# Per-sample conditional layers with FiLM, top-two expert routing and rotated adapters

A Trainium2 kernel in raw Bass, and a series of changes to it. Each change is traced through the code, then its result is given.

Sixteen samples of 128 tokens pass through a per-sample expert layer, a FiLM-modulated normalisation, a top-two mixture of experts in two halves, and a final per-sample adapter layer with rotations. The tensor engine runs matmuls and transposes into eight shared PSUM banks, the scalar engine evacuates them with activations, and the vector engine does statistics, routing and combining. The gpsimd queue adds biases, computes reciprocal square roots and issues the row gathers, while the sync queue streams weights and stores expert rows. Token rows go to `h_dram`, are gathered block by block through a 16-slot ring, and return through `y_dram`. Every cross-engine dependency, including each reuse of a bank or ring slot, is ordered by a hand-placed semaphore count.

## The inputs

The reference program's inputs, by name, type and shape:

~~~text
x: float32 [16, 128, 128]
itok_B_0_7: int32 [16]
itok_B_6_14: int32 [16]
condB_theta: float32 [16]
condB_phi: float32 [16]
itok_B_0_15: int32 [16]
L0_cond_Wi: float32 [8, 128, 512]
L0_cond_bi: float32 [8, 512]
L0_cond_Wo: float32 [8, 512, 128]
L0_cond_bo: float32 [8, 128]
L0_cond_gamma: float32 [8, 128]
L0_cond_beta: float32 [8, 128]
L1_cond_ln_g: float32 [128]
L1_cond_ln_b: float32 [128]
L1_cond_subj_emb: float32 [32, 64]
L1_cond_hyp_w1: float32 [64, 128]
L1_cond_hyp_b1: float32 [128]
L1_cond_hyp_w2: float32 [128, 128]
L1_cond_hyp_b2: float32 [128]
L1_cond_sty_w1: float32 [128, 64]
L1_cond_sty_b1: float32 [64]
L1_cond_sty_w2: float32 [64, 256]
L1_cond_sty_b2: float32 [256]
L1_cond_router_w: float32 [128, 8]
L1_cond_exp_w1: float32 [8, 128, 512]
L1_cond_exp_b1: float32 [8, 512]
L1_cond_exp_w2: float32 [8, 512, 128]
L1_cond_exp_b2: float32 [8, 128]
L3_cond_down_W: float32 [32, 128]
L3_cond_down_b: float32 [32]
L3_cond_up_W: float32 [128, 32]
L3_cond_up_b: float32 [128]
L3_cond_expert_W: float32 [16, 32, 32]
L3_cond_expert_b: float32 [16, 32]
L3_cond_domain_emb: float32 [16, 32]
L3_cond_ln_gamma: float32 [128]
L3_cond_ln_beta: float32 [128]
~~~

## The kernel

This version passes the check below. Parts that the changes do not touch are left out, as marked.

~~~python
from contextlib import ExitStack
import concourse.bass as bass
from concourse import mybir
F32 = mybir.dt.float32
BF16 = mybir.dt.bfloat16
I32 = mybir.dt.int32
U32 = mybir.dt.uint32
ALU = mybir.AluOpType
ACT = mybir.ActivationFunctionType
AX = mybir.AxisListType
P = 128
ROUND = 12582912.0
TWO_PI_HI = 6.28125
TWO_PI_LO = 0.0019353071795864769
PI = 3.1415925
def small_layout(sizes):
    at, cols = {}, 0
    for name, width in sizes:
        at[name] = (cols, width)
        cols += width
    return at, cols
def conditional_layers_kernel(nc, x, ids3, l0_wi, l0_wo, l0_rows, small_in, exp_w1, exp_w2, exp_b2,
                              l3_w, l3_rows, out, small_sizes, subjects):
    NB, S, D = x.shape
# ... lines 25 to 27 left out
    NS = subjects
    SE, SH, SM = (at[name][1] for name in ("emb", "hyp_w1", "sty_w1"))
    E3, A, _ = l3_w.shape
    FC = FF // P
    GS = 4
    NG = NB // GS
    GW = GS * D
    TOPK = 2
    HALVES = 2
    HB = NB // HALVES
    HG = NG // HALVES
    KT = TOPK * HB
    BL = (TOPK * HB * S + E1 * (P - 1)) // P
    NBLK = HALVES * BL
    MT = E3 + 2
    W0_SLOTS = 6
    RING, YRING, TRING, WRING = 16, 4, 3, 6
    LEAD = 11
    WARM_START = (4, 3, 4)
    UNITS = [(GS * g, GS) for g in range(HG)] + [(b, 2) for b in range(GS * HG, NB, 2)]
    NU = len(UNITS)
    assert S == P and D == P and GW == 512 and FC * P == 512
    h_dram = [nc.dram_tensor(f"h_rows{h}", (HB * P, D), F32, kind="Internal").ap() for h in range(HALVES)]
    y_dram = [nc.dram_tensor(f"slot_rows{h}", (BL * P, D), F32, kind="Internal").ap() for h in range(HALVES)]
    with ExitStack() as ctx:
        def sb(name, shape, dt=F32):
            return ctx.enter_context(nc.sbuf_tensor(name, shape, dt))
        def sem(name):
            return ctx.enter_context(nc.semaphore(name))
        bank = [ctx.enter_context(nc.psum_tensor(f"bank{i}", [P, 512], F32)) for i in range(8)]
# ... lines 58 to 83 left out
        S_SIGN = col["sign"]
# ... lines 85 to 132 left out
        top_v = sb("top_v", [P, NB, 8])
        top_i = sb("top_i", [P, GS, 8], U32)
        pick = [sb(f"pick{h}", [P, TOPK, E1, HB], BF16) for h in range(HALVES)]
        both = [sb(f"both{h}", [P, E1, HB], BF16) for h in range(HALVES)]
# ... lines 137 to 140 left out
        blk_start = sb("blk_start", [P, E1])
        slot_e = sb("slot_e", [P, TOPK, E1, HB])
        slot = sb("slot", [P, KT])
        slot_i = sb("slot_i", [P, HALVES, KT], I32)
        blk_of = sb("blk_of", [P, KT])
        blk_of_bf = sb("blk_of_bf", [P, KT], BF16)
        in_blk = sb("in_blk", [P, KT])
        hot_in = sb("hot_in", [P, KT, P], BF16)
        hot_blk = sb("hot_blk", [P, KT, 2, BL], BF16)
        rest = sb("rest", [1, 512])
        hot_tmp = sb("hot_tmp", [P, KT, BL], BF16)
        src_p = sb("src_p", [P, BL])
        src_i = sb("src_i", [P, NBLK], I32)
        exp_cmp = sb("exp_cmp", [1, BL, E1])
        exp_f = sb("exp_f", [1, BL])
        exp_i = sb("exp_i", [1, NBLK], I32)
        soft = sb("soft", [P, NB, 8])
        soft_in = sb("soft_in", [P, NB, 8])
        soft_s = sb("soft_s", [P, 4, NB])
# ... lines 160 to 170 left out
        b3 = part("l3_b", E3)
        e3 = part("l3_emb", E3)
        w3 = sb("w3", [A, E3, A])
        c3 = sb("c3", [A, MT])
        bias3 = sb("bias3", [MT, D])
# ... lines 176 to 178 left out
        dw_rot = sb("dw_rot", [P, NB, A])
        dw_tmp = sb("dw_tmp", [P, NB, A])
        zg3 = sb("zg3", [P, 2, GS, D])
        a3 = sb("a3", [A + 1, 2, GW])
        st3 = sb("st3", [P, 2 * GS, 6])
        mv3 = sb("mv3", [P, 2 * GS, 2])
        ve3 = sb("ve3", [P, 2 * GS])
        rs3 = sb("rs3", [P, 2 * GS])
        nmr3 = sb("nmr3", [P, 2 * GS])
        assert NG * TOPK * GS * D <= 2 * W0_SLOTS * FF
        y_in = w0_place[:, 0:NG * TOPK * GS * D].rearrange("p (g k t d) -> p g k t d", g=NG, k=TOPK, t=GS)
        rot = x_sb
        by_sample = lambda t: t[:].rearrange("p i k d -> p (i k) d")
        u_a, z3, zg3, o3 = by_sample(z0), by_sample(zg), by_sample(zg3), by_sample(z1)
        u_b = xbT[:].rearrange("p i (k d) -> p (i k) d", k=GS)
        uT = xT[:].rearrange("p i c -> p (i c)")
        a3 = a3[:].rearrange("p i c -> p (i c)")
        place = lambda u: UNITS[u][0] % (2 * GS)
        unit = lambda u: range(UNITS[u][1])
        there = lambda u: slice(place(u), place(u) + UNITS[u][1])
        wide = lambda u: slice(place(u) * P, (place(u) + UNITS[u][1]) * P)
        earlier = lambda u: next(v for v in range(u - 1, -1, -1)
                                 if place(v) <= place(u) < place(v) + UNITS[v][1]) if UNITS[u][0] >= 2 * GS else None
        samples_to = lambda u: sum(n for _, n in UNITS[:u + 1])
        l_ids = sem("l_ids")
        l_x = [sem(f"l_x{g}") for g in range(NG)]
        l_bo = sem("l_bo")
        l_wi = [sem(f"l_wi{s}") for s in range(W0_SLOTS)]
# ... lines 207 to 274 left out
        v_u3 = sem("v_u3")
        p_uT = sem("p_uT")
        a_uT = sem("a_uT")
        p_dn3 = sem("p_dn3")
        a_gelu3 = sem("a_gelu3")
        p_res3 = sem("p_res3")
        p_up3 = sem("p_up3")
        v_var3 = sem("v_var3")
        g_rstd3 = sem("g_rstd3")
        v_nmr3 = sem("v_nmr3")
        a_z3 = sem("a_z3")
        v_o3 = sem("v_o3")
        class Chain:
            def __init__(self, eng, s):
                self.eng, self.s, self.n = eng, s, 0
            def do(self, ins):
                self.n += 1
                return ins.then_inc(self.s, 1)
            def settle(self):
                self.eng.wait_ge(self.s, self.n)
            def wait_for(self, count):
                self.eng.wait_ge(self.s, count)
        block = ctx.enter_context(nc.Block())
        row = lambda ap: ap.rearrange("(o n) -> o n", o=1)
        x_bank = bank[0]
        up_bank = lambda i: bank[1 + i % 2]
        down_bank = lambda g: bank[3 + g % 2]
        z_bank = lambda g: bank[5] if g % 2 == 0 else bank[0]
        logit_bank, row_bank, inv_bank = bank[6], bank[7], bank[5]
        logits = lambda g, k: (logit_bank, inv_bank)[g % 2][:, k * E1:(k + 1) * E1]
        RANK = HB * E1
        rank_in = logit_bank[:, P:P + RANK]
        rank_all = logit_bank[:, P + RANK:P + 2 * RANK]
        y_bank = lambda n: bank[3 + n % 2][:, 0:D]
        got_bank = lambda n: bank[3 + n % 2][:, P:2 * P]
        m3_bank = (bank[0], bank[7], bank[0], bank[7])
        pro = bank[7]
        q_se, q_h1, q_h2, q_s1, q_ga, q_be, q_bo = (pro[:, NB * i:NB * (i + 1)] for i in range(7))
        q_c3 = pro[0:A, 7 * NB:7 * NB + MT]
        q_bias3 = bank[5][0:MT, 0:D]
        uT_bank = (bank[5], bank[5], bank[5], bank[3], bank[5], bank[3])
        dn3_bank = (bank[6], bank[6], bank[6], bank[4], bank[6], bank[4])
        o3_bank = (bank[7], bank[0], bank[1], bank[2], bank[7], bank[0])
        used_by = lambda banks, u: [v for v in range(u) if banks[v] is banks[u]][-1:]
        @block.sync
        def _(sp):
            sp.dma_start(ids[:].rearrange("p k b -> p (k b)"), row(ids3).to_broadcast([NS, 3 * NB])).then_inc(l_ids, 16)
            sp.wait_ge(l_ids, 16)
            def load_rows0(g):
                for b in range(GS * g, GS * (g + 1)):
                    e = sp.value_load(ids[0:1, 0, b:b + 1], min_val=0, max_val=E0 - 1)
                    sp.dma_start(rows0[:, b].rearrange("p i d -> p (i d)"),
                                 l0_rows[bass.ds(e, 1), 1:3].rearrange("o i d -> o (i d)").to_broadcast([P, 2 * D]))\
                        .then_inc(l_rows0[g], 16)
            for b in range(NB):
# ... lines 330 to 341 left out
                if b == 9:
                    sp.dma_start(w3[:], l3_w.rearrange("e o a -> o e a")).then_inc(l_w3, 16)
                if b == 12:
                    load_rows0(2)
# ... lines 346 to 352 left out
            def load_w1(n):
                e = sp.value_load(exp_i[0:1, n:n + 1], min_val=0, max_val=E1 - 1)
                if n >= WRING:
                    sp.wait_ge(p_u, n - WRING + 1)
                sp.dma_start(w1_now[:, n % WRING, :], exp_w1[bass.ds(e, 1)].rearrange("o d f -> d (o f)"))\
                    .then_inc(l_w1[n % WRING], 16)
            def store_y(n):
                sp.wait_ge(v_y, n + 1)
                m = n % BL
                sp.dma_start(y_dram[n // BL][m * P:(m + 1) * P], y_blk[:, n % YRING, :]).then_inc(st_y[n % YRING], 16)
# ... lines 363 to 380 left out
        def _(pool):
            g_ = nc.gpsimd
            ch = Chain(pool, gc)
            g_.memset(ones_row[:], 1.0).then_inc(k_pool, 1)
            g_.memset(ident[:], 0.0).then_inc(k_pool, 1)
            g_.iota(col_i[:], [[1, P]], base=0, channel_multiplier=0).then_inc(k_pool, 1)
            g_.iota(part_i[:], [[0, 1]], base=0, channel_multiplier=1).then_inc(k_pool, 1)
            pool.wait_ge(k_pool, 4)
            g_.affine_select(out=ident[:], in_=ident[:], compare_op=ALU.not_equal, fill=1.0, base=0,
                             pattern=[[-1, P]], channel_multiplier=1).then_inc(k_pool, 1)
            g_.memset(minus_half[:], -0.5).then_inc(k_pool, 1)
            g_.memset(ones_bf[:], 1.0).then_inc(k_pool, 1)
            g_.memset(behind[:], -1.0).then_inc(k_pool, 1)
            g_.memset(scan_mask[:], 1.0).then_inc(k_pool, 1)
            g_.memset(a3[:], 1.0).then_inc(k_pool, 1)
            pool.wait_ge(k_pool, 10)
            g_.affine_select(out=behind[:], in_=behind[:], compare_op=ALU.is_ge, fill=0.0, base=0,
                             pattern=[[-1, P]], channel_multiplier=1).then_inc(k_pool, 1)
            g_.memset(scan_mask[:, :, 0:1], 0.0).then_inc(k_pool, 1)
            over_tokens = lambda v: v.rearrange("p (b o) -> p b o", o=1).to_broadcast([P, GS, P])
            def add_bo(g):
                pool.wait_ge(a_xT, g + 1)
                if g == 0:
                    pool.wait_ge(v_pro, 1)
                if g >= 2:
                    pool.wait_ge(p_sum, g - 1)
                g_.tensor_tensor(xbT[:, g % 2].rearrange("p (b s) -> p b s", b=GS),
                                 xT[:, g % 2].rearrange("p (b s) -> p b s", b=GS),
                                 over_tokens(bo_cols[:, GS * g:GS * (g + 1)]), ALU.add).then_inc(g_xbo, 1)
            def power(kind, g):
                pool.wait_ge(v_var[kind], g + 1)
                g_.tensor_tensor(rstd[:, kind, g % 2, :], veps[:, kind, g % 2, :], minus_half[:], ALU.pow)\
                    .then_inc(g_rstd[kind], 1)
            def hot_tiles(h):
                pool.wait_ge(v_tmp, h + 1)
                if h > 0:
                    pool.wait_ge(p_inv, h)
                g_.tensor_tensor(hot_blk[:, :, 1, :].rearrange("p (k t) n -> p k t n", k=TOPK),
                                 hot_tmp[:].rearrange("p (k t) n -> p k t n", k=TOPK),
                                 col_bf[:, 0:HB].rearrange("p (o t q) -> p o t q", o=1, q=1)
                                 .to_broadcast([P, TOPK, HB, BL]), ALU.mult).then_inc(g_hot, 1)
            def gather(n):
                if n >= RING:
                    pool.wait_ge(p_gT, n - RING + 1)
                g_.indirect_dma_start(got[:, n % RING, :], None, h_dram[n // BL],
                                      bass.IndirectOffsetOnAxis(ap=src_i[:, n:n + 1], axis=0))\
                    .then_inc(gat[n % RING], 16)
                if n >= 2:
                    pause()
            def pause():
                ch.do(g_.memset(rest[:], 0.0))
                ch.settle()
            def stored(h):
                pool.wait_ge(v_slot, h + 1)
                for i in range(YRING):
                    pool.wait_ge(st_y[i], 16 * len(range(i, (h + 1) * BL, YRING)))
            def fetch_row(u, t, k):
                h, j = t // HB, k * HB + t % HB
                g_.indirect_dma_start(y_in[:, t // GS, k, t % GS, :], None, y_dram[h],
                                      bass.IndirectOffsetOnAxis(ap=slot_i[:, h, j:j + 1], axis=0))\
                    .then_inc(l_y[u], 16)
            def rows_of(u):
                return [(u, t, k) for t in range(UNITS[u][0], UNITS[u][0] + UNITS[u][1]) for k in range(TOPK)]
            def fetch(u):
                for row_ in rows_of(u):
                    fetch_row(*row_)
            def power3(u):
                pool.wait_ge(v_var3, u + 1)
                g_.tensor_tensor(rs3[:, there(u)], ve3[:, there(u)], minus_half[:, 0:UNITS[u][1]], ALU.pow)\
                    .then_inc(g_rstd3, 1)
            add_bo(0)
            add_bo(1)
            power(0, 0)
            add_bo(2)
            power(1, 0)
            power(0, 1)
            power(1, 1)
            power(2, 0)
            add_bo(3)
            power(2, 1)
            power(0, 2)
            hot_tiles(0)
            pool.wait_ge(v_idx, 1)
            pool.wait_ge(st_h[0], 16)
            pool.wait_ge(st_h[1], 16)
            for n in range(BL):
                gather(n)
                if n == 1:
# ... lines 469 to 480 left out
            pool.wait_ge(st_h[2], 16)
            pool.wait_ge(st_h[3], 16)
            for n in range(BL, BL + LEAD):
                gather(n)
            stored(0)
            first_half = rows_of(0) + rows_of(1)
            for i in range(max(len(first_half), BL - LEAD)):
                if i < len(first_half):
                    fetch_row(*first_half[i])
                    pause()
                if BL + LEAD + i < NBLK:
                    gather(BL + LEAD + i)
                if i == 13:
                    power3(0)
            power3(1)
            stored(1)
            fetch(2)
            fetch(3)
            power3(2)
# ... lines 500 to 505 left out
        def _(act):
            a_ = nc.scalar
            def load_x(g):
                act.dma_start(x_sb[:, GS * g:GS * (g + 1), :],
                              x[GS * g:GS * (g + 1)].rearrange("b s d -> s b d")).then_inc(l_x[g], 16)
            def evac_xT(g):
                act.wait_ge(p_xT, g + 1)
                if g >= 2:
                    act.wait_ge(p_up, GS * (g - 1))
                    act.wait_ge(g_xbo, g - 1)
                a_.activation(xT[:, g % 2, :], x_bank[:], ACT.Copy).then_inc(a_xT, 1)
            def film_h(g, first=0, past=GS):
                if first == 0:
                    act.wait_ge(v_film, g + 1)
                    if g >= 2:
                        act.wait_ge(p_rt, g - 1)
                for k in range(first, past):
                    a_.activation(hT[:, g % 2, k * P:(k + 1) * P], z_bank(g)[:, k * P:(k + 1) * P],
                                  ACT.Identity, bias=film[:, g % 2, 1, k:k + 1],
                                  scale=film[:, g % 2, 0, k:k + 1]).then_inc(a_hT, 1)
            def store_rows(g):
                act.wait_ge(p_rt, g + 1)
                if g >= 2:
                    act.wait_ge(st_h[g - 2], 16)
                a_.activation(h_row[:, g % 2], row_bank[:], ACT.Copy).then_inc(a_hrow, 1)
                act.wait_ge(a_hrow, g + 1)
                act.dma_start(h_dram[g // HG].rearrange("(t p) d -> p t d", p=P)
                              [:, GS * (g % HG):GS * (g % HG + 1), :], h_row[:, g % 2])\
                    .then_inc(st_h[g], 16)
            def expert0(b):
                return act.value_load(ids[0:1, 0, b:b + 1], min_val=0, max_val=E0 - 1)
# ... lines 537 to 546 left out
            for b in range(NB):
# ... lines 548 to 550 left out
                for c in range(FC):
                    last = a_.activation(act0[:, b % 2, c, :], up_bank(b)[:, c * P:(c + 1) * P], ACT.Gelu,
                                         bias=cols[:, bass.ds(e * FC + (R_BI + c), 1)])
                last.then_inc(a_gelu, 1)
                if b + 1 < NB:
                    e = expert0(b + 1)
                g, k = divmod(b, GS)
                if k == 1 and g + 1 < NG:
                    evac_xT(g + 1)
                if k == 0 and g + 2 < NG:
                    load_x(g + 2)
                if b == 3:
                    act.dma_start(rows3[:].rearrange("p i d -> p (i d)"),
                                  row(l3_rows.rearrange("i d -> (i d)")).to_broadcast([P, 3 * D]))\
                        .then_inc(l_rows3, 16)
                if b == 8:
                    act.wait_ge(v_soft_in, 1)
                    a_.activation(g_exp[:], g_abs[:], ACT.Exp, scale=-1.0).then_inc(ac, 1)
                    act.wait_ge(ac, 2)
                    a_.activation(g_ln[:], g_exp[:], ACT.Ln, bias=1.0).then_inc(a_soft, 1)
                if b == 11:
                    film_h(0)
                if b == 12:
                    film_h(1)
                if b == 13:
                    store_rows(0)
                if b == 14:
                    store_rows(1)
            def hot_rows(h):
                act.wait_ge(v_tmp, h + 1)
                if h > 0:
                    act.wait_ge(p_inv, h)
                a_.activation(hot_blk[:, :, 0, :], hot_tmp[:], ACT.Identity, scale=part_f[:, 0:1]).then_inc(a_hot, 1)
            act.wait_ge(v_arg, 1)
            a_.activation(trig[:], arg[:], ACT.Sin).then_inc(a_trig, 1)
            hot_rows(0)
            def evac_m3(i):
                act.wait_ge(p_m3, i + 1)
                a_.activation(m3[0:A, GS * i:GS * (i + 1), :], m3_bank[i][0:A, :], ACT.Copy).then_inc(a_m3, 1)
            evac_m3(0)
            evac_m3(1)
            for i in range(E3, MT):
                last = a_.activation(m3[0:A, i, :], uwT, ACT.Copy)
            last.then_inc(a_m3, 1)
            def transposed(n):
                act.wait_ge(p_gT, n + 1)
                if n >= TRING:
                    act.wait_ge(p_u, n - TRING + 1)
                a_.activation(gotT[:, n % TRING, :], got_bank(n), ACT.Copy).then_inc(a_gT, 1)
            def block_expert(n):
                return act.value_load(exp_i[0:1, n:n + 1], min_val=0, max_val=E1 - 1)
            def hidden(n, e):
                act.wait_ge(p_u, n + 1)
                if n >= 2:
                    act.wait_ge(p_y, n - 1)
                for c in range(FC):
                    last = a_.activation(hid[:, n % 2, c, :], up_bank(n)[:, c * P:(c + 1) * P], ACT.Relu,
                                         bias=cols[:, bass.ds(e * FC + (R_B1 + c), 1)])
                last.then_inc(a_hid, 1)
            def evac_uT(u):
                act.wait_ge(p_uT, u + 1)
                if earlier(u) is not None:
                    act.wait_ge(p_res3, earlier(u) + 1)
                a_.activation(uT[:, wide(u)], uT_bank[u][:, 0:UNITS[u][1] * P], ACT.Copy).then_inc(a_uT, 1)
            def gelu3(u):
                act.wait_ge(p_dn3, u + 1)
                if earlier(u) is not None:
                    act.wait_ge(p_up3, earlier(u) + 1)
                a_.activation(a3[0:A, wide(u)], dn3_bank[u][0:A, 0:UNITS[u][1] * P], ACT.Gelu,
                              bias=cols[0:A, R_DB:R_DB + 1]).then_inc(a_gelu3, 1)
# ... lines 621 to 632 left out
            e = block_expert(0)
            for k in range(NBLK):
                hidden(k, e)
                if k + 1 == BL:
                    act.wait_ge(v_exp, 2)
                if k + 1 < NBLK:
                    e = block_expert(k + 1)
                if k + 2 < NBLK:
                    transposed(k + 2)
                if k == 6:
                    film_h(2)
                if k == 7:
                    film_h(3)
                if k == 9:
                    store_rows(2)
                if k == 10:
                    store_rows(3)
                if k == 13:
                    hot_rows(1)
                if k == 15:
                    act.wait_ge(v_smax, 1)
                    a_.activation(soft[:], soft_in[:], ACT.Exp).then_inc(a_sexp, 1)
                if k == 17:
                    a_.activation(warm[:], ones_row[:], ACT.Gelu).then_inc(ac, 1)
                if k == 19:
                    evac_m3(2)
                if k == 20:
                    evac_m3(3)
                if k == 37:
                    evac_uT(0)
                if k == 38:
                    gelu3(0)
                if k == 44:
                    evac_uT(1)
                if k == 45:
                    gelu3(1)
            norm3(0)
# ... lines 670 to 678 left out
        def _(pe):
            t_ = nc.tensor
            def mm(out_, lhsT, rhs, start=True, stop=True):
                return t_.matmul(out_, lhsT, rhs, start=start, stop=stop)
            def keep_warm(n, place, rhs):
                for _ in range(n):
                    mm(place[:, 0:rhs.shape[1]], ident[:], rhs).then_inc(p_warm, 1)
            def x_transposes(g):
                pe.wait_ge(l_x[g], 16)
                if g >= 1:
                    pe.wait_ge(a_xT, g)
                for k in range(GS):
                    last = t_.transpose(x_bank[:, k * P:(k + 1) * P], x_sb[:, GS * g + k, :], ident[:])
                last.then_inc(p_xT, 1)
            def hypernetwork(i):
                if i == 0:
# ... lines 695 to 697 left out
                    mm(q_bo, bo_rows[:], pick_l0[:])
                    mm(q_se[0:SE], emb_sb, pick_subj[:]).then_inc(p_pro, 1)
                else:
                    pe.wait_ge(v_pro, i)
                if i == 1:
                    mm(q_h1[0:SH], hw1, hyp_a[:]).then_inc(p_pro, 1)
                if i == 2:
                    mm(q_h2[0:SH], hw2, hyp_b[:]).then_inc(p_pro, 1)
                if i == 3:
                    mm(q_s1[0:SM], sw1, hyp_c[:]).then_inc(p_pro, 1)
                if i == 4:
                    mm(q_ga, sw2[:, 0:D], hyp_d[:])
                    mm(q_be, sw2[:, D:2 * D], hyp_d[:])
                    mm(q_c3, b3, ident[0:E3, 0:MT], stop=False)
                    mm(q_c3, e3, pick_tab[:], start=False).then_inc(p_pro, 1)
            def up(b):
                pe.wait_ge(a_xT, b // GS + 1)
                pe.wait_ge(l_wi[b % W0_SLOTS], 16 * (b // W0_SLOTS + 1))
                if b >= 2:
                    pe.wait_ge(a_gelu, b - 1)
                for c in range(FC):
                    last = mm(up_bank(b)[:, c * P:(c + 1) * P], wi[:, b % W0_SLOTS, c * P:(c + 1) * P],
                              xT[:, (b // GS) % 2, (b % GS) * P:(b % GS + 1) * P])
                last.then_inc(p_up, 1)
            def down(b):
                g, k = divmod(b, GS)
                ks = slice(k * P, (k + 1) * P)
                pe.wait_ge(a_gelu, b + 1)
                pe.wait_ge(l_wo[b % W0_SLOTS], 16 * (b // W0_SLOTS + 1))
                if k == 0 and g >= 2:
# ... lines 728 to 732 left out
                if k == 0:
                    pe.wait_ge(g_xbo, g + 1)
                last = mm(down_bank(g)[:, ks], xbT[:, g % 2, ks], ident[:], start=False, stop=(k == GS - 1))
                if k == GS - 1:
                    last.then_inc(p_sum, 1)
            def z_transposes(g):
                if g >= 2:
                    pe.wait_ge(a_hT, GS * (g - 1))
                if g == 1:
                    pe.wait_ge(a_xT, NG)
                for k in range(GS):
                    pe.wait_ge(v_z1, GS * g + k + 1)
                    last = t_.transpose(z_bank(g)[:, k * P:(k + 1) * P], z1[:, g % 2, k, :], ident[:])
                last.then_inc(p_zT, 1)
            def route(g):
                if g >= 2:
                    pe.wait_ge(v_top, g - 1)
                if g == 0:
                    pe.wait_ge(v_pro, 5)
                for k in range(GS):
                    pe.wait_ge(a_hT, GS * g + k + 1)
                    last = mm(logits(g, k), hT[:, g % 2, k * P:(k + 1) * P], rw)
                last.then_inc(p_logit, 1)
                if g >= 1:
                    pe.wait_ge(a_hrow, g)
                for k in range(GS):
                    last = t_.transpose(row_bank[:, k * P:(k + 1) * P], hT[:, g % 2, k * P:(k + 1) * P], ident[:])
                last.then_inc(p_rt, 1)
            def rank(h):
                pe.wait_ge(v_top, HG * (h + 1))
                flat = both[h][:].rearrange("p e t -> p (e t)")
                mm(rank_in, behind[:], flat)
                mm(rank_all, ones_bf[:], flat).then_inc(p_rank, 1)
            def inverse(h):
                pe.wait_ge(g_hot, h + 1)
                pe.wait_ge(a_hot, h + 1)
                for j in range(KT):
                    if j % 4 == 0:
                        pe.wait_ge(v_hot, 4 * h + j // 4 + 1)
                    last = mm(inv_bank[:, 0:2 * BL], hot_in[:, j, :],
                              hot_blk[:, j].rearrange("p a n -> p (a n)"), start=(j == 0), stop=(j == KT - 1))
                last.then_inc(p_inv, 1)
# ... lines 775 to 797 left out
                if b == 14:
                    rank(0)
            down(NB - 1)
            pe.wait_ge(v_pro, 5)
            pe.wait_ge(l_rows3, 16)
            mm(q_bias3, c3[:], uwT, stop=False)
            mm(q_bias3, ones_row[:], ub, start=False).then_inc(p_bias, 1)
            pe.wait_ge(v_bias, 1)
            inverse(0)
            def experts3(i):
                if i == 0:
                    pe.wait_ge(l_w3, 16)
                    pe.wait_ge(a_hT, 2 * GS)
                if i == 1:
                    pe.wait_ge(a_hrow, 2)
                if i == 2:
                    pe.wait_ge(a_hT, NG * GS)
                if i == 3:
                    pe.wait_ge(a_hrow, NG)
                for e in range(GS * i, GS * (i + 1)):
                    last = mm(m3_bank[i][0:A, (e % GS) * D:(e % GS + 1) * D], w3[:, e, :], uwT)
                last.then_inc(p_m3, 1)
            experts3(0)
            experts3(1)
            pe.wait_ge(l_w2, 16 * (E1 + 1))
            def rows_T(n):
                pe.wait_ge(gat[n % RING], 16 * (n // RING + 1))
                if n >= 4:
                    pe.wait_ge(v_y, n - 3)
                t_.transpose(got_bank(n), got[:, n % RING, :], ident[:]).then_inc(p_gT, 1)
            def blk_up(n):
                pe.wait_ge(a_gT, n + 1)
                pe.wait_ge(l_w1[n % WRING], 16 * (n // WRING + 1))
                if n >= 2:
                    pe.wait_ge(a_hid, n - 1)
                for c in range(FC):
                    last = mm(up_bank(n)[:, c * P:(c + 1) * P], w1_now[:, n % WRING, c * P:(c + 1) * P],
                              gotT[:, n % TRING, :])
                last.then_inc(p_u, 1)
# ... lines 837 to 846 left out
            def l3_T(u):
                for v in used_by(uT_bank, u):
                    pe.wait_ge(a_uT, v + 1)
                for k in unit(u):
                    pe.wait_ge(v_u3, UNITS[u][0] + k + 1)
                    last = t_.transpose(uT_bank[u][:, k * P:(k + 1) * P], u_b[:, place(u) + k, :], ident[:])
                last.then_inc(p_uT, 1)
# ... lines 854 to 862 left out
            def l3_residual(u):
                for v in used_by(o3_bank, u):
                    pe.wait_ge(a_z3, v + 1)
                for k in unit(u):
                    i = place(u) + k
                    last = mm(o3_bank[u][:, k * P:(k + 1) * P], uT[:, i * P:(i + 1) * P], rot[:, UNITS[u][0] + k, :],
                              start=(k == 0), stop=False)
                last.then_inc(p_res3, 1)
            def l3_up(u):
                b, n = UNITS[u]
                pe.wait_ge(a_gelu3, u + 1)
                for k in unit(u):
                    i = place(u) + k
                    e = pe.value_load(m_idx[0:1, b + k:b + k + 1], min_val=0, max_val=MT - 1)
                    last = mm(o3_bank[u][:, k * P:(k + 1) * P], a3[:, i * P:(i + 1) * P],
                              m3[:, bass.ds(e, 1), :].rearrange("p o d -> p (o d)"), start=False, stop=(k == n - 1))
                last.then_inc(p_up3, 1)
            pe.wait_ge(v_exp, 1)
            pe.wait_ge(a_gelu, NB)
            pe.wait_ge(v_l0, NG)
            rows_T(0)
            rows_T(1)
            for k in range(NBLK + 1):
                if k == BL + 1:
                    pe.wait_ge(v_exp, 2)
                if k >= 1:
                    e = pe.value_load(exp_i[0:1, k - 1:k], min_val=0, max_val=E1 - 1)
                if k < NBLK:
# ... lines 891 to 898 left out
                    z_transposes(3)
                if k == 8:
                    route(2)
                if k == 9:
                    route(3)
                if k == 11:
                    rank(1)
                if k == 16:
                    inverse(1)
                if k == 19:
                    experts3(2)
                if k == 20:
                    experts3(3)
                if k == 37:
                    pe.wait_ge(a_m3, 5)
                    pe.wait_ge(l_m3, 16)
                    pe.wait_ge(v_rot, 1)
                    pe.wait_ge(v_midx, 1)
                    l3_T(0)
                if k == 38:
                    l3_down(0)
                    l3_residual(0)
                if k == 39:
                    l3_up(0)
# ... lines 923 to 935 left out
        def _(dve):
# ... lines 937 to 982 left out
            settle()
            v_.tensor_scalar(arg[:], arg[:], PI, -PI, ALU.min, ALU.max).then_inc(v_arg, 1)
            dve.wait_ge(p_pro, 2)
            v_.tensor_scalar(hyp_b[:], q_h1, cols[:, R_H1:R_H1 + 1], 0.0, ALU.add, ALU.max).then_inc(v_pro, 1)
            dve.wait_ge(p_pro, 3)
            v_.tensor_scalar(hyp_c[:], q_h2, cols[:, R_H2:R_H2 + 1], None, ALU.add).then_inc(v_pro, 1)
# ... lines 989 to 996 left out
            v_.scalar_tensor_tensor(out=g_abs[:], in0=g_pre[:], scalar=-1.0, in1=g_pre[:],
                                    op0=ALU.mult, op1=ALU.max).then_inc(v_soft_in, 1)
            do(v_.tensor_scalar(g_pos[:], g_pre[:], 0.0, 1e-8, ALU.max, ALU.add))
            v_.tensor_tensor(g_sq[:], cols[:, R_LG:R_LG + 1], cols[:, R_LG:R_LG + 1], ALU.mult).then_inc(v_pro, 1)
# ... lines 1001 to 1006 left out
            def film_gain():
                dve.wait_ge(a_soft, 1)
                do(v_.tensor_tensor(film_g[:], g_pos[:], g_ln[:], ALU.add))
                settle()
            def stats(kind, g, src):
                before = ch.n
                for k in range(GS):
                    do(v_.bn_stats(st[:, kind, g % 2, k, :], src(k)))
                for k in range(GS):
                    ch.wait_for(before + k + 1)
                    do(v_.bn_aggr(mv[:, kind, g % 2, k, :], st[:, kind, g % 2, k, :]))
                settle()
            def l0_stats(g):
                dve.wait_ge(p_sum, g + 1)
                stats(0, g, lambda k: down_bank(g)[:, k * P:(k + 1) * P])
                v_.tensor_scalar(veps[:, 0, g % 2, :], mv[:, 0, g % 2, :, 1], 1e-12, None, ALU.add)\
                    .then_inc(v_var[0], 1)
            def l0_centre_scale(g):
                dve.wait_ge(l_rows0[g], 16 * GS)
                for k in range(GS):
                    last = v_.scalar_tensor_tensor(
                        out=z0[:, g % 2, k, :], in0=down_bank(g)[:, k * P:(k + 1) * P],
                        scalar=mv[:, 0, g % 2, k, 0:1], in1=rows0[:, GS * g + k, 0, :],
                        op0=ALU.subtract, op1=ALU.mult)
                last.then_inc(v_l0, 1)
            def l0_spread_shift(g):
                dve.wait_ge(g_rstd[0], g + 1)
                dve.wait_ge(v_l0, g + 1)
                for k in range(GS):
                    do(v_.scalar_tensor_tensor(
                        out=x1[:, GS * g + k, :], in0=z0[:, g % 2, k, :], scalar=rstd[:, 0, g % 2, k:k + 1],
                        in1=rows0[:, GS * g + k, 1, :], op0=ALU.mult, op1=ALU.add))
                settle()
            def l1_stats(g):
                stats(1, g, lambda k: x1[:, GS * g + k, :])
                v_.tensor_scalar(veps[:, 1, g % 2, :], mv[:, 1, g % 2, :, 1], 1e-5, None, ALU.add)\
                    .then_inc(v_var[1], 1)
            def l1_norm(g):
                dve.wait_ge(g_rstd[1], g + 1)
                if g >= 2:
                    dve.wait_ge(p_zT, g - 1)
                for k in range(GS):
                    v_.tensor_scalar(z1[:, g % 2, k, :], x1[:, GS * g + k, :], mv[:, 1, g % 2, k, 0:1],
                                     rstd[:, 1, g % 2, k:k + 1], ALU.subtract, ALU.mult).then_inc(v_z1, 1)
            g_col, b_col = cols[:, R_LG:R_LG + 1], cols[:, R_LB:R_LB + 1]
            def row_stats(g):
# ... lines 1053 to 1056 left out
                if g >= 2:
                    dve.wait_ge(a_hT, GS * (g - 1))
                f = film[:, g % 2]
                do(v_.tensor_scalar(f[:, 2, :], mv[:, 2, g % 2, :, 0], g_col, b_col, ALU.mult, ALU.add))
# ... lines 1061 to 1068 left out
                do(v_.tensor_scalar(f[:, 0, :], f[:, 4, :], g_col, None, ALU.mult))
                do(v_.tensor_tensor(f[:, 5, :], f[:, 4, :], f[:, 3, :], ALU.mult))
                settle()
                v_.tensor_tensor(f[:, 1, :], f[:, 5, :], film_b[:, bs], ALU.add).then_inc(v_film, 1)
            def top2(g):
                dve.wait_ge(p_logit, g + 1)
                h, ts = g // HG, slice(GS * (g % HG), GS * (g % HG + 1))
                before = ch.n
                for k in range(GS):
                    do(v_.max(top_v[:, GS * g + k, :], logits(g, k)))
                for k in range(GS):
                    ch.wait_for(before + k + 1)
                    do(v_.max_index(top_i[:, k, :], top_v[:, GS * g + k, :], logits(g, k)))
                settle()
                for c in range(TOPK):
                    do(v_.tensor_tensor(pick[h][:, c, :, ts],
                                        col_f[:, 0:E1].rearrange("p (e o) -> p e o", o=1).to_broadcast([P, E1, GS]),
                                        top_i[:, :, c].rearrange("p (o t) -> p o t", o=1).to_broadcast([P, E1, GS]),
                                        ALU.is_equal))
                settle()
                v_.tensor_tensor(both[h][:, :, ts], pick[h][:, 0, :, ts], pick[h][:, 1, :, ts], ALU.add)\
                    .then_inc(v_top, 1)
            flat = lambda t: t[:].rearrange("p e t -> p (e t)")
            def count_blocks(h):
                dve.wait_ge(p_rank, h + 1)
# ... lines 1094 to 1134 left out
            def hot_slots(first, past):
                for j in range(first, past):
                    last = v_.tensor_scalar(hot_in[:, j, :], col_bf[:], in_blk[:, j:j + 1], None, ALU.is_equal)
                    if j % 4 == 3:
                        last.then_inc(v_hot, 1)
# ... lines 1140 to 1150 left out
            def sources(h):
                dve.wait_ge(p_inv, h + 1)
                do(v_.tensor_copy(src_p[:], inv_bank[:, 0:BL]))
                settle()
                v_.scalar_tensor_tensor(out=src_i[:, h * BL:(h + 1) * BL], in0=inv_bank[:, BL:2 * BL],
                                        scalar=float(P), in1=src_p[:], op0=ALU.mult, op1=ALU.add).then_inc(v_idx, 1)
# ... lines 1157 to 1182 left out
            def rotations(first, past):
                n = past - first
                do(v_.tensor_tensor(
                    rot[:, first:past, :].rearrange("p b (q j) -> p b q j", j=2),
                    pair_mask[:].rearrange("p (o q r) -> p o q r", o=1, r=1).to_broadcast([P, n, P // 2, 2]),
                    rot_cs[:, :, first:past].rearrange("p j (b o) -> p b o j", o=1).to_broadcast([P, n, P // 2, 2]),
                    ALU.mult))
# ... lines 1190 to 1199 left out
            def add_b2(n, e):
                dve.wait_ge(p_y, n + 1)
                if n >= YRING:
                    dve.wait_ge(st_y[n % YRING], 16 * (n // YRING))
                v_.tensor_tensor(y_blk[:, n % YRING, :], y_bank(n),
                                 b2_tab[:, bass.ds(e, 1), :].rearrange("p o d -> p (o d)"), ALU.add)\
                    .then_inc(v_y, 1)
            def combine(u, ks):
# ... lines 1208 to 1216 left out
                for i, k in enumerate(ks):
                    ch.wait_for(before + i + 1)
                    t = UNITS[u][0] + k
                    v_.scalar_tensor_tensor(out=u_b[:, place(u) + k, :], in0=y_in[:, t // GS, 1, t % GS, :],
                                            scalar=gates[:, 1, t:t + 1], in1=u_a[:, place(u) + k, :],
                                            op0=ALU.mult, op1=ALU.add).then_inc(v_u3, 1)
            def stats3(u):
# ... lines 1224 to 1227 left out
                for k in unit(u):
                    ch.wait_for(before + k + 1)
                    do(v_.bn_aggr(mv3[:, place(u) + k, :], st3[:, place(u) + k, :]))
                settle()
                v_.tensor_scalar(ve3[:, there(u)], mv3[:, there(u), 1], 1e-5, None, ALU.add).then_inc(v_var3, 1)
            def shift_of_norm3(u):
                dve.wait_ge(g_rstd3, u + 1)
                v_.scalar_tensor_tensor(out=nmr3[:, there(u)], in0=mv3[:, there(u), 0], scalar=-1.0,
                                        in1=rs3[:, there(u)], op0=ALU.mult, op1=ALU.mult).then_inc(v_nmr3, 1)
            over_k = lambda v, u: v.rearrange("p (o d) -> p o d", o=1).to_broadcast([P, UNITS[u][1], D])
            def scale_shift3(u):
                dve.wait_ge(a_z3, u + 1)
                do(v_.tensor_tensor(zg3[:, there(u), :], z3[:, there(u), :], over_k(g3, u), ALU.mult))
                settle()
                if earlier(u) is not None:
                    dve.wait_ge(s_out[earlier(u)], 16)
                v_.tensor_tensor(o3[:, there(u), :], zg3[:, there(u), :], over_k(be3, u), ALU.add).then_inc(v_o3, 1)
# ... lines 1245 to 1280 left out
            def b2_of(n):
                return dve.value_load(exp_i[0:1, n:n + 1], min_val=0, max_val=E1 - 1)
# ... lines 1283 to 1349 left out
def kernel(**inputs):
# ... lines 1351 to 1356 left out
    def columns(v):
        v = v.reshape(-1, min(v.shape[-1], P))
        return _np.pad(v.T, ((0, P - v.shape[1]), (0, 0)))
    def down(m):
        return _np.pad(m, ((0, P - m.shape[0]), (0, 0)))
# ... lines 1362 to 1364 left out
    small = [
        ("angle", _np.tile(_np.stack([th, th, ph, ph]), (d // 4, 1))),
        ("sign", _np.tile(_np.array([[-1.0], [1.0]], _np.float32), (d // 2, 1))),
# ... lines 1368 to 1403 left out
    for name, v in laid_out:
        v = _np.ascontiguousarray(v)
        arrays[f"in_{name}"] = v
        args.append(nc.dram_tensor(f"in_{name}", v.shape, _mybir.dt.from_np(v.dtype), kind="ExternalInput").ap())
    args.append(nc.dram_tensor("out_dram", a["x"].shape, _mybir.dt.float32, kind="ExternalOutput").ap())
# ... lines 1409 to 1413 left out
~~~

## The check

Each version is built for the chip and then run in the instruction-level simulator with its race detector on. The run must end, and the outputs must be finite and agree with the reference within bounds. A version can fail by a data race (a PSUM bank conflict among them), a semaphore race, a deadlock, NaN or inf, wrong values, a read of memory that it has not written, or a refusal by the build. The simulator fills memory that was never written with NaN and refuses most reads of bytes that still belong to an earlier tile.

## Change 1, to the kernel above

~~~diff
--- before.py
+++ after.py
@@ -454,9 +454,9 @@
             add_bo(2)
             power(1, 0)
             power(0, 1)
+            add_bo(3)
             power(1, 1)
             power(2, 0)
-            add_bo(3)
             power(2, 1)
             power(0, 2)
             hot_tiles(0)
@@ -487,7 +487,6 @@
             for i in range(max(len(first_half), BL - LEAD)):
                 if i < len(first_half):
                     fetch_row(*first_half[i])
-                    pause()
                 if BL + LEAD + i < NBLK:
                     gather(BL + LEAD + i)
                 if i == 13:
~~~

The change issues `add_bo(3)` on the gpsimd queue before `power(1, 1)` and `power(2, 0)`, and drops the `pause()` after each `fetch_row` in the first-half loop. Two things are to be checked: whether the `a_xT` and `p_sum` counts awaited by `add_bo(3)` are reachable without those two `power` calls, and whether semaphores alone order every `fetch_row` against the writes to `slot_i` and `y_dram`.

`add_bo(3)` waits for `a_xT` of 4 and, through `pool.wait_ge(p_sum, g - 1)`, for `p_sum` of 2. `power(0, 1)`, still ahead of it, waits for the second `v_var[0]`, which `l0_stats(1)` raises only after its own wait for `p_sum` of 2. The fourth `a_xT` comes from `evac_xT(3)` in scalar trip 9, whose `g_xbo` wait of 2 is met by `add_bo(0)` and `add_bo(1)`. `power(2, 0)` serves `film_h(0)`, later on that queue at `b == 11`. `power(1, 1)` serves `z_transposes(1)`, which itself waits `pe.wait_ge(a_xT, NG)`. Both counts are reachable without them.

`pause()` fills `rest` and waits on that fill alone, so it ordered no vector write and no store. The loop fetches samples 0 to 7, hence only `slot_i[:, 0]` and `y_dram[0]`. `stored(0)` stands before the loop and awaits `v_slot` of 1 and 16 per half-0 store on each `st_y`. `add_b2` awaits a slot's previous store before its next `v_y`, so each count means landed data. Later stores go to `y_dram[1]`.

Verdict: it passes the check.

Result: the version passed the check.

## Change 2, on top of change 1

This one passes the check and is taken as given; later changes start from it.

~~~diff
--- before.py
+++ after.py
@@ -147,7 +147,6 @@
         in_blk = sb("in_blk", [P, KT])
         hot_in = sb("hot_in", [P, KT, P], BF16)
         hot_blk = sb("hot_blk", [P, KT, 2, BL], BF16)
-        rest = sb("rest", [1, 512])
         hot_tmp = sb("hot_tmp", [P, KT, BL], BF16)
         src_p = sb("src_p", [P, BL])
         src_i = sb("src_i", [P, NBLK], I32)
@@ -301,13 +300,12 @@
         down_bank = lambda g: bank[3 + g % 2]
         z_bank = lambda g: bank[5] if g % 2 == 0 else bank[0]
         logit_bank, row_bank, inv_bank = bank[6], bank[7], bank[5]
-        logits = lambda g, k: (logit_bank, inv_bank)[g % 2][:, k * E1:(k + 1) * E1]
         RANK = HB * E1
         rank_in = logit_bank[:, P:P + RANK]
         rank_all = logit_bank[:, P + RANK:P + 2 * RANK]
         y_bank = lambda n: bank[3 + n % 2][:, 0:D]
         got_bank = lambda n: bank[3 + n % 2][:, P:2 * P]
-        m3_bank = (bank[0], bank[7], bank[0], bank[7])
+        m3_bank = (bank[0], bank[1], bank[2], bank[7])
         pro = bank[7]
         q_se, q_h1, q_h2, q_s1, q_ga, q_be, q_bo = (pro[:, NB * i:NB * (i + 1)] for i in range(7))
         q_c3 = pro[0:A, 7 * NB:7 * NB + MT]
@@ -425,11 +423,6 @@
                 g_.indirect_dma_start(got[:, n % RING, :], None, h_dram[n // BL],
                                       bass.IndirectOffsetOnAxis(ap=src_i[:, n:n + 1], axis=0))\
                     .then_inc(gat[n % RING], 16)
-                if n >= 2:
-                    pause()
-            def pause():
-                ch.do(g_.memset(rest[:], 0.0))
-                ch.settle()
             def stored(h):
                 pool.wait_ge(v_slot, h + 1)
                 for i in range(YRING):
@@ -583,11 +576,9 @@
             act.wait_ge(v_arg, 1)
             a_.activation(trig[:], arg[:], ACT.Sin).then_inc(a_trig, 1)
             hot_rows(0)
-            def evac_m3(i):
+            for i in range(4):
                 act.wait_ge(p_m3, i + 1)
                 a_.activation(m3[0:A, GS * i:GS * (i + 1), :], m3_bank[i][0:A, :], ACT.Copy).then_inc(a_m3, 1)
-            evac_m3(0)
-            evac_m3(1)
             for i in range(E3, MT):
                 last = a_.activation(m3[0:A, i, :], uwT, ACT.Copy)
             last.then_inc(a_m3, 1)
@@ -653,10 +644,6 @@
                     a_.activation(soft[:], soft_in[:], ACT.Exp).then_inc(a_sexp, 1)
                 if k == 17:
                     a_.activation(warm[:], ones_row[:], ACT.Gelu).then_inc(ac, 1)
-                if k == 19:
-                    evac_m3(2)
-                if k == 20:
-                    evac_m3(3)
                 if k == 37:
                     evac_uT(0)
                 if k == 38:
@@ -744,16 +731,15 @@
                     last = t_.transpose(z_bank(g)[:, k * P:(k + 1) * P], z1[:, g % 2, k, :], ident[:])
                 last.then_inc(p_zT, 1)
             def route(g):
-                if g >= 2:
-                    pe.wait_ge(v_top, g - 1)
-                if g == 0:
+                if g >= 1:
+                    pe.wait_ge(a_hrow, g)
+                    pe.wait_ge(v_top, g)
+                else:
                     pe.wait_ge(v_pro, 5)
                 for k in range(GS):
                     pe.wait_ge(a_hT, GS * g + k + 1)
-                    last = mm(logits(g, k), hT[:, g % 2, k * P:(k + 1) * P], rw)
+                    last = mm(logit_bank[:, k * E1:(k + 1) * E1], hT[:, g % 2, k * P:(k + 1) * P], rw)
                 last.then_inc(p_logit, 1)
-                if g >= 1:
-                    pe.wait_ge(a_hrow, g)
                 for k in range(GS):
                     last = t_.transpose(row_bank[:, k * P:(k + 1) * P], hT[:, g % 2, k * P:(k + 1) * P], ident[:])
                 last.then_inc(p_rt, 1)
@@ -803,21 +789,17 @@
             mm(q_bias3, ones_row[:], ub, start=False).then_inc(p_bias, 1)
             pe.wait_ge(v_bias, 1)
             inverse(0)
-            def experts3(i):
-                if i == 0:
-                    pe.wait_ge(l_w3, 16)
+            pe.wait_ge(l_w3, 16)
+            for e in range(E3):
+                if e == 0:
                     pe.wait_ge(a_hT, 2 * GS)
-                if i == 1:
+                if e == GS:
+                    pe.wait_ge(a_gelu, NB)
+                if e == 3 * GS:
                     pe.wait_ge(a_hrow, 2)
-                if i == 2:
-                    pe.wait_ge(a_hT, NG * GS)
-                if i == 3:
-                    pe.wait_ge(a_hrow, NG)
-                for e in range(GS * i, GS * (i + 1)):
-                    last = mm(m3_bank[i][0:A, (e % GS) * D:(e % GS + 1) * D], w3[:, e, :], uwT)
-                last.then_inc(p_m3, 1)
-            experts3(0)
-            experts3(1)
+                last = mm(m3_bank[e // GS][0:A, (e % GS) * D:(e % GS + 1) * D], w3[:, e, :], uwT)
+                if e % GS == GS - 1:
+                    last.then_inc(p_m3, 1)
             pe.wait_ge(l_w2, 16 * (E1 + 1))
             def rows_T(n):
                 pe.wait_ge(gat[n % RING], 16 * (n // RING + 1))
@@ -877,7 +859,7 @@
                               m3[:, bass.ds(e, 1), :].rearrange("p o d -> p (o d)"), start=False, stop=(k == n - 1))
                 last.then_inc(p_up3, 1)
             pe.wait_ge(v_exp, 1)
-            pe.wait_ge(a_gelu, NB)
+            pe.wait_ge(a_m3, 5)
             pe.wait_ge(v_l0, NG)
             rows_T(0)
             rows_T(1)
@@ -904,12 +886,7 @@
                     rank(1)
                 if k == 16:
                     inverse(1)
-                if k == 19:
-                    experts3(2)
-                if k == 20:
-                    experts3(3)
                 if k == 37:
-                    pe.wait_ge(a_m3, 5)
                     pe.wait_ge(l_m3, 16)
                     pe.wait_ge(v_rot, 1)
                     pe.wait_ge(v_midx, 1)
@@ -1074,10 +1051,10 @@
                 h, ts = g // HG, slice(GS * (g % HG), GS * (g % HG + 1))
                 before = ch.n
                 for k in range(GS):
-                    do(v_.max(top_v[:, GS * g + k, :], logits(g, k)))
+                    do(v_.max(top_v[:, GS * g + k, :], logit_bank[:, k * E1:(k + 1) * E1]))
                 for k in range(GS):
                     ch.wait_for(before + k + 1)
-                    do(v_.max_index(top_i[:, k, :], top_v[:, GS * g + k, :], logits(g, k)))
+                    do(v_.max_index(top_i[:, k, :], top_v[:, GS * g + k, :], logit_bank[:, k * E1:(k + 1) * E1]))
                 settle()
                 for c in range(TOPK):
                     do(v_.tensor_tensor(pick[h][:, c, :, ts],
~~~

## Change 3, on top of change 2

~~~diff
--- before.py
+++ after.py
@@ -789,17 +789,21 @@
             mm(q_bias3, ones_row[:], ub, start=False).then_inc(p_bias, 1)
             pe.wait_ge(v_bias, 1)
             inverse(0)
-            pe.wait_ge(l_w3, 16)
-            for e in range(E3):
-                if e == 0:
+            def experts3(i):
+                if i == 0:
+                    pe.wait_ge(l_w3, 16)
                     pe.wait_ge(a_hT, 2 * GS)
-                if e == GS:
-                    pe.wait_ge(a_gelu, NB)
-                if e == 3 * GS:
+                if i == 1:
                     pe.wait_ge(a_hrow, 2)
-                last = mm(m3_bank[e // GS][0:A, (e % GS) * D:(e % GS + 1) * D], w3[:, e, :], uwT)
-                if e % GS == GS - 1:
-                    last.then_inc(p_m3, 1)
+                if i == 2:
+                    pe.wait_ge(a_hT, NG * GS)
+                if i == 3:
+                    pe.wait_ge(a_hrow, NG)
+                for e in range(GS * i, GS * (i + 1)):
+                    last = mm(m3_bank[i][0:A, (e % GS) * D:(e % GS + 1) * D], w3[:, e, :], uwT)
+                last.then_inc(p_m3, 1)
+            experts3(0)
+            experts3(1)
             pe.wait_ge(l_w2, 16 * (E1 + 1))
             def rows_T(n):
                 pe.wait_ge(gat[n % RING], 16 * (n // RING + 1))
@@ -859,7 +863,7 @@
                               m3[:, bass.ds(e, 1), :].rearrange("p o d -> p (o d)"), start=False, stop=(k == n - 1))
                 last.then_inc(p_up3, 1)
             pe.wait_ge(v_exp, 1)
-            pe.wait_ge(a_m3, 5)
+            pe.wait_ge(a_gelu, NB)
             pe.wait_ge(v_l0, NG)
             rows_T(0)
             rows_T(1)
~~~

The change wraps the tensor engine's `w3` matmuls in `experts3(i)`, calls it for 0 and 1, and replaces the `a_m3` wait before `rows_T(0)` with one on `a_gelu`. Two things are to be checked: whether `p_m3` reaches every count that the scalar engine's evacuation loop awaits, and whether each `m3_bank` entry is free when written and evacuated before `blk_up` reuses it.

`experts3(i)` raises `p_m3` once, on the last of its four matmuls. The calls between `inverse(0)` and `rows_T(0)` are `experts3(0)` and `experts3(1)`, so `p_m3` reaches 2 there. The scalar loop `for i in range(4):` awaits `p_m3` of 1, 2, 3 and 4. Its third trip wants 3 against 2.

For the banks, `experts3(0)` writes `bank[0]` after `a_hT` of 8, when `film_h(1)` has read it. `experts3(1)` writes `bank[1]` after `down(NB - 1)` has awaited `a_gelu` of 16. The first two copies drain both, so the banks written so far are clean.

The tensor engine stops as well. The tensor engine passes `pe.wait_ge(a_gelu, NB)`, issues `rows_T(0)` and `rows_T(1)`, and stops in `blk_up(0)` on `a_gT` of 1. `transposed(0)` raises it, but `transposed` is defined behind the stuck scalar loop, so `a_gT` stays 0. The diff adds no third call of `experts3`, in the block loop or elsewhere, so nothing raises `p_m3` to 3. The scalar engine waits on the tensor engine and the tensor engine on the scalar engine.

Verdict: it deadlocks.

Result: the version deadlocked.

~~~text
DeadlockException: Deadlock detected!
simulate(): machine quiescent with 10 timeline(s) still parked — deadlock:
  Core 0: ACT is stuck at I-2428 (Activation, kernel.py:581): p_m3 (Sem217) is 2 and must be >= 3. Everything found on this core that adds to it has run; PE I-4905 (Matmult, kernel.py:668) is the last in program order.
  Core 0: PE is stuck at I-4915 (EventSemaphore, just before kernel.py:668): a_gT (Sem223) is 0 and must be >= 1. ACT I-2435 (Activation, kernel.py:589) would add 1, but comes 5 instructions after I-2428, where ACT is stuck; 45 more instructions would add to it.
  Core 0: PL is stuck at I-1450 (TensorTensor, kernel.py:410): v_var2 (Sem192) is 2 and must be >= 3. DVE I-8045 (TensorScalarPtr, kernel.py:1035) would add 1, but comes 33 instructions after I-9881, where DVE is stuck; 1 more instruction would add to it.
[cut]
~~~

## Change 4, on top of change 2

~~~diff
--- before.py
+++ after.py
@@ -555,7 +555,7 @@
                     act.dma_start(rows3[:].rearrange("p i d -> p (i d)"),
                                   row(l3_rows.rearrange("i d -> (i d)")).to_broadcast([P, 3 * D]))\
                         .then_inc(l_rows3, 16)
-                if b == 8:
+                if b == 7:
                     act.wait_ge(v_soft_in, 1)
                     a_.activation(g_exp[:], g_abs[:], ACT.Exp, scale=-1.0).then_inc(ac, 1)
                     act.wait_ge(ac, 2)
@@ -563,10 +563,10 @@
                 if b == 11:
                     film_h(0)
                 if b == 12:
-                    film_h(1)
-                if b == 13:
                     store_rows(0)
                 if b == 14:
+                    film_h(1)
+                if b == 15:
                     store_rows(1)
             def hot_rows(h):
                 act.wait_ge(v_tmp, h + 1)
@@ -575,8 +575,9 @@
                 a_.activation(hot_blk[:, :, 0, :], hot_tmp[:], ACT.Identity, scale=part_f[:, 0:1]).then_inc(a_hot, 1)
             act.wait_ge(v_arg, 1)
             a_.activation(trig[:], arg[:], ACT.Sin).then_inc(a_trig, 1)
-            hot_rows(0)
             for i in range(4):
+                if i == 2:
+                    hot_rows(0)
                 act.wait_ge(p_m3, i + 1)
                 a_.activation(m3[0:A, GS * i:GS * (i + 1), :], m3_bank[i][0:A, :], ACT.Copy).then_inc(a_m3, 1)
             for i in range(E3, MT):
@@ -629,17 +630,20 @@
                     e = block_expert(k + 1)
                 if k + 2 < NBLK:
                     transposed(k + 2)
-                if k == 6:
-                    film_h(2)
                 if k == 7:
-                    film_h(3)
+                    film_h(2, 0, 2)
+                if k == 8:
+                    film_h(2, 2, GS)
                 if k == 9:
+                    film_h(3, 0, 2)
                     store_rows(2)
                 if k == 10:
+                    film_h(3, 2, GS)
+                if k == 11:
                     store_rows(3)
-                if k == 13:
+                if k == 15:
                     hot_rows(1)
-                if k == 15:
+                if k == 14:
                     act.wait_ge(v_smax, 1)
                     a_.activation(soft[:], soft_in[:], ACT.Exp).then_inc(a_sexp, 1)
                 if k == 17:
~~~

The change reorders scalar-engine work: the FiLM gain's `Exp`/`Ln`, `film_h`, `store_rows`, the `soft` exponential and `hot_rows` move, and `film_h(2)` and `film_h(3)` are split. Two things are to be checked: whether `hot_rows(0)` can raise `a_hot` for `inverse(0)` given the `p_m3` waits before it, and whether `film_h(3, 2, GS)` can raise `a_hT` for `route(3)` without needing a later `blk_up`.

`inverse(0)` stops on `pe.wait_ge(a_hot, h + 1)`, a count of 1, and the `w3` loop that raises `p_m3` is queued behind it. The scalar loop now takes `p_m3` of 1 and 2 before `hot_rows(0)` at `i == 2`. Each count stays 0 for want of the other: a circle. `film_h(3, 2, GS)` follows `hidden(10)`, which awaits `p_u` of 11, so `route(3)`, called at `k == 9`, does need block 10's `blk_up`.

A stop also arises earlier, in layer 0. `film_h(1)` moved to `b == 14`, behind that trip's `Gelu`, which reads `up_bank(14)` and needs `up(14)`, the fifteenth `p_up`. `route(1)` asks for `a_hT` of 5, and `film_h(0)` gives 4. With `up(14)` queued behind `route(1)`, the tensor engine waits for `film_h(1)`, the scalar engine for `up(14)`, and `top2(1)` for `p_logit` of 2. That is met first, because `inverse(0)` comes after `down(NB - 1)`. With `up(14)` ahead, the queue would still stop at `inverse(0)`. Either order deadlocks.

Verdict: it deadlocks.

Result: the version deadlocked.

~~~text
DeadlockException: Deadlock detected!
simulate(): machine quiescent with 42 timeline(s) still parked — deadlock:
  core 0 I-1412: parked on SemWait { wait: SyncWait { sync_type: semaphore, id: 209, ant_name: Some("v_tmp"), wait_mode: sem_ge_imm, wait_value: Some(1), wait_reg: None }, receive_overhead_ns: 35 }
  core 0 I-1415: parked on DeviceAcquire { device: Engine { engine: Pool, component: WAIT_STAGE }, role: OTHER, parts: DeviceParts { mask: 65535, mode: 0 } }
  core 0 I-2338: parked on SemWait { wait: SyncWait { sync_type: semaphore, id: 186, ant_name: Some("p_up"), wait_mode: sem_ge_imm, wait_value: Some(15), wait_reg: None }, receive_overhead_ns: 4 }
  core 0 I-4819: parked on DeviceAcquire { device: Engine { engine: PE, component: WAIT_STAGE }, role: OTHER, parts: DeviceParts { mask: 65535, mode: 0 } }
[cut]
~~~
